# A change to a kernel

A Trainium2 kernel in raw Bass. Each change is traced through the code before it is run; then its result is given, and at the end why.

## The inputs

The reference program's inputs, by name, type and shape:

~~~text
L0_attn_x: float32 [16, 256, 128]
L0_attn_W_in: float32 [128, 512]
L0_attn_conv_w: float32 [4, 1, 256]
L0_attn_conv_b: float32 [256]
L0_attn_W_x: float32 [256, 96]
L0_attn_W_dt: float32 [64, 256]
L0_attn_b_dt: float32 [256]
L0_attn_A_log: float32 [256, 16]
L0_attn_D: float32 [256]
L0_attn_W_out: float32 [256, 128]
L0_ffn_gate_w: float32 [128, 64]
L0_ffn_gate_b: float32 [64]
L0_ffn_w1: float32 [64, 128, 512]
L0_ffn_b1: float32 [64, 512]
L0_ffn_w2: float32 [64, 512, 128]
L0_ffn_b2: float32 [64, 128]
~~~

## The kernel

This version passes the check below. Parts that the changes do not touch are left out, as marked.

~~~python
import concourse.bass as bass
from concourse import mybir
from contextlib import ExitStack
FP = mybir.dt.float32
BF = mybir.dt.bfloat16
I32 = mybir.dt.int32
U32 = mybir.dt.uint32
ALU = mybir.AluOpType
ACT = mybir.ActivationFunctionType
P = 128
T = 4096
D = 128
NI = T // P
E = 64
CAP = 64
H = 512
HC = H // P
K = 3
PAIRS = E // 2
RING = 8
ROUNDS = PAIRS // RING
BS, SEQ = 16, 256
C2 = 2
NS = 16
DTR = 64
KC = 4
CH = 512
NQ = T // CH
EPS = 1e-5
PIECES = [(0, 4), (4, 8), (8, 16), (16, 24), (24, 32)]
OUT_PIECES = [(0, 8), (8, 16), (16, 24), (24, 28), (28, 32)]
PIECE = [next(q for q, (i0, i1) in enumerate(PIECES) if i0 <= 4 * g < i1) for g in range(8)]
class Sems:
    def __init__(self, ctx, nc, prefix):
        self._c, self._nc, self._p, self._d = ctx, nc, prefix, {}
    def again(self, use, totals):
        return Use(self, use, totals)
    def __call__(self, name):
        if name not in self._d:
            self._d[name] = self._c.enter_context(self._nc.semaphore(f"{self._p}_{name}"))
        return self._d[name]
class Use:
    def __init__(self, sems, use, totals):
        self._s, self._u, self._t = sems, use, totals
    def __call__(self, name):
        return self._s(name)
    def at(self, name, value):
        return self._s(name), self._u * self._t[name] + value
LN_TOTALS = dict(stats=NI, meanvar=NI, rstd=13, normed=24, normed_act=8, transposed=8, xT=8)
MOE_TOTALS = dict(logits=4, m8=NI, ix8=NI, ixf=1, mdiff=1, gexp=1, gs=3, V=K, marks=2, mask=2, before=1, offset=1,
                  prefix=1, picked=7, WH=K, WL=1, WL_pool=K - 1, place=K, code=1, code_sb=1, slotcode=1, decode=10, xn_stored=16,
                  zeroed=16 * K, x_psum=PAIRS, xt=PAIRS, h_psum=PAIRS, hs=PAIRS, ht_psum=PAIRS, hb=PAIRS,
                  hT=PAIRS, y_psum=PAIRS, yo=PAIRS, gdiag=K * NI // 4 * 3, sum=8, x=8, x4=K * 8)
def macaron(nc, x_in, W_in, conv_w, conv_b, W_x, W_dt, b_dt, A_log, D_w, W_out,
            gate_w, gate_b, w1, b1, w2, b2, out):
    ctx = ExitStack()
    with ctx:
        def sb(name, shape, dt=FP):
            return ctx.enter_context(nc.sbuf_tensor(name, shape, dt))
        xn_dram = [nc.dram_tensor(f"xn_dram{f}", [T, D], FP).ap() for f in range(2)]
        y_dram = [nc.dram_tensor(f"y_dram{f}", [K * T, D], FP).ap() for f in range(2)]
        X = sb("X", [P, NI, D])
        R1 = sb("R1", [P, 4096])
        R2 = sb("R2", [P, 4096])
        BIG = sb("BIG", [P, 32768])
        ident = sb("ident", [P, P])
        zeros = sb("zeros", [P, 512])
        gw = sb("gw", [P, E])
        gb = sb("gb", [1, E])
        b1T = sb("b1T", [P, PAIRS * HC * 2])
        Win = sb("Win", [P, 2 * C2 * P])
        vrow = sb("vrow", [8, C2 * P])
        vcol = sb("vcol", [P, C2, 8])
        Wx = sb("Wx", [P, C2, DTR + 2 * NS])
        diagD = sb("diagD", [P, C2, P])
        Wdt = sb("Wdt", [DTR, C2 * P])
        Wout = sb("Wout", [P, C2, D])
        An = sb("An", [P, C2, NS])
        sel = sb("sel", [P, 2 * NS], BF)
        state_more = sb("state_more", [P, 2, C2 * CH])
        stack = sb("stack", [P, T], BF)
        st = sb("st", [P, NI, 6])
        mv = sb("mv", [P, NI, 2])
        rstd = sb("rstd", [P, NI])
        rs = sb("rs", [P, 3, NI])
        nmr = sb("nmr", [P, NI])
        gate = sb("gate", [P, NI, K])
        gsum = sb("gsum", [P, NI])
        low = sb("low", [P, K, NI], BF)
        high = sb("high", [P, 1])
        earlier = sb("earlier", [P, P], BF)
        diag_m = sb("diag_m", [P, P], BF)
        ones = sb("ones", [P, E], BF)
        one = sb("one", [1, P])
        ixb = sb("ixb", [P, K, NI], BF)
        ci = sb("ci", [P, PAIRS], I32)
        gtmp = sb("gtmp", [P, 1])
        tok_idx = sb("tok_idx", [P, PAIRS], I32)
        row_idx = sb("row_idx", [P, PAIRS], I32)
        small = stack[:, :].bitcast(FP)
        rows = small[0:E, 0:H]
        m8 = small[:, 640:896].rearrange("p (i k) -> p i k", k=8)
        ix8 = small[:, 896:1152].bitcast(U32).rearrange("p (i k) -> p i k", k=8)
        code_sb = small[:, 1152:1152 + CAP]
        rf = small[:, 1280:1280 + 5 * PAIRS].rearrange("p (m j) -> p m j", m=5)
        XN = R1[:, :].rearrange("p (i d) -> p i d", d=D)
        XT = R2[:, :]
        wbuf = [BIG[:, 2048 * s:2048 * s + 2048] for s in range(RING)]
        wbuf += [R1[:, 2048:4096], state_more[:, :, :].rearrange("p u n -> p (u n)")]
        w1s = [w[:, 0:1024].rearrange("p (a h) -> p a h", a=2) for w in wbuf]
        w2s = [w[:, 1024:2048].rearrange("p (a c d) -> p a c d", a=2, c=HC) for w in wbuf]
        B0 = 2048 * RING
        V = R2[:, 0:3072].bitcast(BF).rearrange("p (k e i) -> p k e i", k=K, i=NI)
        mask = R2[:, 3072:4096].bitcast(BF).rearrange("p (e i) -> p e i", i=NI)
        marks = BIG[:, B0:B0 + 1024].bitcast(BF).rearrange("p (e i) -> p e i", i=NI)
        prefix = BIG[:, B0 + 1024:B0 + 2048].bitcast(BF).rearrange("p (e i) -> p e i", i=NI)
        W = BIG[:, B0 + 2048:B0 + 8192].bitcast(BF)\
            .rearrange("p (k w e i) -> p k w e i", k=K, w=2, i=NI)
        B1 = B0 + 8192
        picked = BIG[:, B1:B1 + 3072].bitcast(BF).rearrange("p (k e i) -> p k e i", k=K, i=NI)
        hs = [BIG[:, B1 + 512 * u:B1 + 512 * u + 512] for u in range(2)]
        hb = [BIG[:, B1 + 1024 + 512 * u:B1 + 1536 + 512 * u] for u in range(2)]
        hT = [BIG[:, B1 + 2048 + 512 * u:B1 + 2560 + 512 * u].rearrange("p (c n) -> p c n", c=HC)
              for u in range(2)]
        xt = [BIG[:, B1 + 3072 + 128 * u:B1 + 3200 + 128 * u] for u in range(2)]
        yo = [BIG[:, B1 + 3328 + 128 * s:B1 + 3456 + 128 * s] for s in range(RING)]
        b2s = [BIG[0:1, B1 + 4352 + 256 * s:B1 + 4608 + 256 * s].rearrange("o (a d) -> o a d", a=2)
               for s in range(RING)]
        B2 = B1 + 4352 + 256 * RING
        iotaE = BIG[:, B2:B2 + 1024].bitcast(BF).rearrange("p (e i) -> p e i", i=NI)
        place = [BIG[:, c:c + 1024].bitcast(BF).rearrange("p (n i) -> p n i", i=NI)
                 for c in (B0, B0 + 1024, B1 + 3072)]
        assert B2 + 1024 <= 32768
        xg = [R1[:, 128 * s:128 * s + 128] for s in range(RING)]
        gdiag = [R2[:, :], BIG[:, B0:B0 + 4096], BIG[:, B0 + 4096:B0 + 8192]]
        YK = BIG[:, 0:K * 4096].rearrange("p (k i d) -> p k i d", k=K, d=D)
        DT, DTU, HH, SG = [BIG[:, 8192 * m:8192 * m + 8192].rearrange("p (h t) -> p h t", h=C2)
                           for m in range(4)]
        cv = BIG[:, 4200:4200 + 2 * C2 * CH].rearrange("p (u h t) -> p u h t", u=2, h=C2)
        ts = R1[0:DTR, 0:2 * CH].rearrange("p (u t) -> p u t", u=2)
        bcr = R1[32:64, 1024:2048].rearrange("p (u t) -> p u t", u=2)
        dA = R1[:, 0:2048].rearrange("p (u h b t) -> p u h b t", u=2, h=C2, b=2)
        prod = R2[:, 0:2048].rearrange("p (u h t) -> p u h t", u=2, h=C2)
        Cs = R2[:, 2048:3072].rearrange("p (u t) -> p u t", u=2)
        AHEAD = 4
        CRED = 2
        ps = ctx.enter_context(nc.psum_tensor("ps", [P, 8, 512], FP))
        L = ps[:, 0:4, :].rearrange("p g (k e) -> p (g k) e", e=E)
        state = [R1[:, 2048:3072], R1[:, 3072:4096], state_more[:, 0, :], state_more[:, 1, :]]
        G = Sems(ctx, nc, "g")
        M = Sems(ctx, nc, "m")
        moe_sems, ln_sems = Sems(ctx, nc, "e"), Sems(ctx, nc, "l")
        F = [moe_sems.again(n, MOE_TOTALS) for n in range(2)]
        LNS = [ln_sems.again(n, LN_TOTALS) for n in range(3)]
        w1v = w1.rearrange("(a j) d h -> j d a h", a=2)
        b2v = b2.rearrange("(a j) d -> j a d", a=2)
        w2v = w2.rearrange("(a j) (p c) d -> j p a (c d)", a=2, c=HC)
        def ln_vector(e, S, before_stats=None):
            for g in range(9):
                for i in range(4 * g, 4 * g + 4) if g < 8 else ():
                    if before_stats:
                        before_stats(i)
                    nc.vector.bn_stats(st[:, i, :], X[:, i, :]).then_inc(S("stats"), 1)
                for i in range(4 * g - 4, 4 * g) if g else ():
                    e.wait_ge(*S.at("stats", i + 1))
                    nc.vector.bn_aggr(mv[:, i, :], st[:, i, :]).then_inc(S("meanvar"), 1)
            n = 0
            def step(instruction):
                nonlocal n
                n += 1
                instruction.then_inc(S("rstd"), 1)
                e.wait_ge(*S.at("rstd", n))
            v, y, z = rs[:, 0, :], rs[:, 1, :], rs[:, 2, :]
            e.wait_ge(*S.at("meanvar", NI))
            step(nc.vector.tensor_scalar(v, mv[:, :, 1], EPS, None, ALU.add))
            step(nc.vector.tensor_single_scalar(z.bitcast(I32), v.bitcast(I32), 1, ALU.arith_shift_right))
            step(nc.vector.tensor_scalar(rstd[:, :].bitcast(I32), z.bitcast(I32), -1.0, float(0x5F3759DF),
                                         ALU.mult, ALU.add))
            for k in range(3):
                step(nc.vector.tensor_tensor(y, rstd[:, :], rstd[:, :], ALU.mult))
                step(nc.vector.scalar_tensor_tensor(out=z, in0=y, scalar=-0.5, in1=v, op0=ALU.mult, op1=ALU.mult))
                step(nc.vector.scalar_tensor_tensor(out=rstd[:, :], in0=z, scalar=1.5, in1=rstd[:, :],
                                                    op0=ALU.add, op1=ALU.mult))
            step(nc.vector.scalar_tensor_tensor(out=nmr[:, :], in0=mv[:, :, 0], scalar=-1.0, in1=rstd[:, :],
                                                op0=ALU.mult, op1=ALU.mult))
            for i in range(NI):
                if i % 4 < 3:
                    nc.vector.tensor_scalar(XN[:, i, :], X[:, i, :], mv[:, i, 0:1], rstd[:, i:i + 1],
                                            ALU.subtract, ALU.mult).then_inc(S("normed"), 1)
        def ln_scalar(e, S):
            e.wait_ge(*S.at("rstd", LN_TOTALS["rstd"]))
            for i in range(3, NI, 4):
                nc.scalar.activation(XN[:, i, :], X[:, i, :], ACT.Identity, bias=nmr[:, i:i + 1],
                                     scale=rstd[:, i:i + 1]).then_inc(S("normed_act"), 1)
        def ln_transpose(e, S, g):
            e.wait_ge(*S.at("normed", 3 * g + 3))
            e.wait_ge(*S.at("normed_act", g + 1))
            if g >= 4:
                e.wait_ge(*S.at("xT", g - 3))
            for k in range(4):
                last = nc.tensor.transpose(ps[:, 4 + g % 4, k * P:(k + 1) * P], XN[:, 4 * g + k, :], ident[:, :])
            last.then_inc(S("transposed"), 1)
        def ln_copy(e, S, g, in_time_order):
            e.wait_ge(*S.at("transposed", g + 1))
            src = ps[:, 4 + g % 4, :].rearrange("d (k p) -> d k p", k=4)
            if in_time_order:
                dst = XT.rearrange("d (p i) -> d i p", i=NI)[:, 4 * g:4 * g + 4, :]
            else:
                dst = XT.rearrange("d (i p) -> d i p", i=NI)[:, 4 * g:4 * g + 4, :]
            nc.scalar.activation(dst, src, ACT.Copy).then_inc(S("xT"), 1)
        EARLY = (2, 3)
        def weights(name, f, r, s):
            if type(r) is int and r == ROUNDS - 1 and s in EARLY:
                b = RING + EARLY.index(s)
                return b, G(f"{name}_{b}"), 16 * (f + 1)
            loads = ROUNDS - (s in EARLY)
            return s, G(f"{name}_{s}"), 16 * (loads * f + r + 1)
        def moe_sync(e, S, f):
            def load_w1(r, s):
                b, loaded, _ = weights("w1", f, r, s)
                e.dma_start(w1s[b], w1v[bass.ds(RING * r + s, 1)].rearrange("o d a h -> (o d) a h"))\
                    .then_inc(loaded, 16)
            def load_w2(r, s):
                b, loaded, _ = weights("w2", f, r, s)
                e.dma_start(wbuf[b][:, 1024:2048].rearrange("p (a h) -> p a h", a=2),
                            w2v[bass.ds(RING * r + s, 1)].rearrange("o p a h -> (o p) a h")).then_inc(loaded, 16)
            def load_b2(r, s):
                e.dma_start(b2s[s], b2v[bass.ds(RING * r + s, 1)]).then_inc(G(f"b2_{s}"), 16)
            def reload_w1(j, s, r):
                if not (type(r) is int and r == ROUNDS - 1 and s in EARLY):
                    e.wait_ge(*S.at("h_psum", j - RING + 1))
                    load_w1(r, s)
            def reload_w2(j, s, r):
                e.wait_ge(*S.at("y_psum", j - RING + 1))
                load_b2(r, s)
                if not (type(r) is int and r == ROUNDS - 1 and s in EARLY):
                    load_w2(r, s)
# ... lines 238 to 243 left out
            load_w2(last, EARLY[1])
            e.wait_ge(*S.at("xn_stored", 16))
            e.wait_ge(*LNS[2 * f].at("transposed", 8))
            load_w1(last, EARLY[0])
# ... lines 248 to 254 left out
            pipeline(e, RING, ROUNDS, [(2, reload_w1), (0, reload_w2)], 1)
            e.wait_ge(*S.at("y_psum", PAIRS))
            for s in range(RING):
                e.wait_ge(G(f"scattered{s}"), 16 * ROUNDS * (f + 1))
# ... lines 259 to 262 left out
        def moe_scalar(e, S, LS, f):
# ... lines 264 to 266 left out
            if f == 0:
                e.wait_ge(G("code"), 5)
            for k in range(K):
                e.wait_ge(*S.at("V", k + 1))
                nc.scalar.activation(W[:, k, 0], V[:, k], ACT.Copy, scale=high[:, 0:1]).then_inc(S("WH"), 1)
            e.wait_ge(*S.at("mdiff", 1))
            nc.scalar.activation(gate[:, :, :], gate[:, :, :], ACT.Exp).then_inc(S("gexp"), 1)
            def xt_copy(j, s, r):
                e.wait_ge(*S.at("x_psum", j + 1))
                if not (type(j) is int and j < 2):
                    e.wait_ge(*S.at("h_psum", j - 1))
                nc.scalar.activation(xt[s % 2], ps[:, 7 * (s % 2), 0:P], ACT.Copy).then_inc(S("xt"), 1)
            def gelu(j, s, r):
                e.wait_ge(*S.at("hb", j + 1))
                if not (type(j) is int and j < 2):
                    e.wait_ge(*S.at("y_psum", j - 1))
                nc.scalar.activation(hT[s % 2].rearrange("p c n -> p (c n)"), hb[s % 2], ACT.Gelu)\
                    .then_inc(S("hT"), 1)
            def gate_diagonals(j, s, r):
                if s % 4 == 3:
                    return
                for k in range(K):
                    nc.scalar.activation(gdiag[k][:, bass.ds(P * j, P)], ident[:, :], ACT.Copy,
                                         scale=gate[:, bass.ds(j, 1), k]).then_inc(S("gdiag"), 1)
# ... lines 291 to 296 left out
        def pipeline(e, ring, rounds, stages, start=0):
            def one(r):
                for s in range(ring):
                    for lead, do in stages:
                        j, slot, rr = ring * r + s + lead, (s + lead) % ring, r + (s + lead) // ring
                        if type(r) is int and not 0 <= j < ring * rounds:
                            continue
                        do(j, slot, rr)
            one(start)
            with e.Fori(start + 1, rounds - 1) as r:
                one(r)
            one(rounds - 1)
        def moe_tensor(e, S, LS, f):
            def logits(g):
                e.wait_ge(*LS.at("xT", 2 * g + 2))
                for k in range(8):
                    i = 8 * g + k
                    last = nc.tensor.matmul(ps[:, g, E * k:E * k + E], XT[:, i * P:i * P + P], gw[:, :],
                                            start=False, stop=(k == 7))
                last.then_inc(S("logits"), 1)
# ... lines 317 to 329 left out
            if f == 0:
                e.wait_ge(G("code"), 5)
            for i in range(NI):
                nc.tensor.matmul(ps[:, 4, 0:E], earlier[:, :], marks[:, :, i], start=(i == 0), stop=False)
            nc.tensor.matmul(ps[:, 4, 0:E], diag_m[:, :], ones[:, :], start=False, stop=True).then_inc(S("before"), 1)
            e.wait_ge(*S.at("WL", 1))
            for k in range(K):
                e.wait_ge(*S.at("WH", k + 1))
                if k:
                    e.wait_ge(*S.at("WL_pool", k))
                e.wait_ge(*S.at("place", k + 1))
                for i in range(NI):
                    last = nc.tensor.matmul(ps[:, 5, 0:CAP], W[:, k].rearrange("p w e i -> p i (w e)")[:, i, :],
                                            place[k][:, :, i], start=(k == 0 and i == 0),
                                            stop=(k == K - 1 and i == NI - 1))
            last.then_inc(S("code"), 1)
            e.wait_ge(*S.at("code_sb", 1))
            for a in range(2):
                last = nc.tensor.matmul(ps[a * CAP:(a + 1) * CAP, 6, 0:2 * PAIRS], code_sb[:, :],
                                        ident[:, :].rearrange("p (w a j) -> p a w j", w=2, a=2)[:, a],
                                        start=True, stop=True)
            last.then_inc(S("slotcode"), 1)
            def later(j):
                return not (type(j) is int and j < 2)
            def t_in(j, s, r):
                e.wait_ge(G(f"gathered{s}"), 16 * (ROUNDS * f + r + 1))
                if later(j):
                    e.wait_ge(*S.at("xt", j - 1))
                nc.tensor.transpose(ps[:, 7 * (s % 2), 0:P], xg[s], ident[:, :]).then_inc(S("x_psum"), 1)
            def mm1(j, s, r):
                e.wait_ge(*S.at("xt", j + 1))
                b, loaded, count = weights("w1", f, r, s)
                e.wait_ge(loaded, count)
                if later(j):
                    e.wait_ge(*S.at("hs", j - 1))
                for a in range(2):
                    last = nc.tensor.matmul(ps[a * CAP:(a + 1) * CAP, 1 + s % 2, :], xt[s % 2][:, a * CAP:(a + 1) * CAP],
                                            w1s[b][:, a, :], start=True, stop=True)
                last.then_inc(S("h_psum"), 1)
            def ht(j, s, r):
                e.wait_ge(*S.at("hs", j + 1))
                if later(j):
                    e.wait_ge(*S.at("hb", j - 1))
                for c in range(HC):
                    last = nc.tensor.transpose(ps[:, 3 + s % 2, c * P:(c + 1) * P],
                                               hs[s % 2].rearrange("n (p c) -> n c p", c=HC)[:, c, :], ident[:, :])
                last.then_inc(S("ht_psum"), 1)
            def mm2(j, s, r):
# ... lines 378 to 383 left out
                for a in range(2):
                    nc.tensor.matmul(ps[a * CAP:(a + 1) * CAP, 5 + s % 2, 0:D], one[:, 0:CAP], b2s[s][:, a, :],
                                     start=True, stop=False)
                for c in range(HC):
                    for a in range(2):
                        last = nc.tensor.matmul(ps[a * CAP:(a + 1) * CAP, 5 + s % 2, 0:D],
                                                hT[s % 2][:, c, a * CAP:(a + 1) * CAP], w2s[b][:, a, c, :],
                                                start=False, stop=(c == HC - 1))
                last.then_inc(S("y_psum"), 1)
            t_in(0, 0, 0)
            t_in(1, 1, 0)
            mm1(0, 0, 0)
            t_in(2, 2, 0)
            mm1(1, 1, 0)
            ht(0, 0, 0)
            pipeline(e, RING, ROUNDS, [(3, t_in), (2, mm1), (1, ht), (0, mm2)])
            e.wait_ge(*S.at("gdiag", MOE_TOTALS["gdiag"]))
            e.wait_ge(*S.at("yo", PAIRS))
            for g in range(8):
                e.wait_ge(G(f"yk{PIECE[g]}"), 16 * K * (f + 1))
                for i in range(4 * g, 4 * g + 3):
                    for k in range(K):
                        last = nc.tensor.matmul(ps[:, g, (i % 4) * P:(i % 4 + 1) * P],
                                                gdiag[k][:, P * i:P * i + P], YK[:, k, i, :],
                                                start=(k == 0), stop=(k == K - 1))
                last.then_inc(S("sum"), 1)
        def moe_vector(e, S, LS, f, before_stats=None):
            ln_vector(e, LS, before_stats)
            for g in range(5):
                for i in range(8 * g - 8, 8 * g) if g else ():
                    e.wait_ge(*S.at("m8", i + 1))
                    nc.vector.max_index(ix8[:, i, :], m8[:, i, :], L[:, i, :]).then_inc(S("ix8"), 1)
                for i in range(8 * g, 8 * g + 8) if g < 4 else ():
                    e.wait_ge(*S.at("logits", g + 1))
                    nc.vector.max(m8[:, i, :], L[:, i, :]).then_inc(S("m8"), 1)
            e.wait_ge(*S.at("ix8", NI))
            nc.vector.tensor_copy(ixb[:, :, :].rearrange("p k i -> p i k"), ix8[:, :, 0:K]).then_inc(S("ixf"), 1)
            nc.vector.tensor_tensor(gate[:, :, :], m8[:, :, 0:K], m8[:, :, 0:1].broadcast_to([P, NI, K]),
                                    ALU.subtract).then_inc(S("mdiff"), 1)
            e.wait_ge(*S.at("ixf", 1))
            e.wait_ge(G("code"), 5 + f)
            for k in range(K):
                nc.vector.tensor_tensor(V[:, k], iotaE, ixb[:, k, :].unsqueeze(1).broadcast_to([P, E, NI]),
                                        ALU.is_equal).then_inc(S("V"), 1)
            for k in range(1, K):
                e.wait_ge(*S.at("V", k + 1))
                if k > 1:
                    e.wait_ge(*S.at("marks", k - 1))
                nc.vector.tensor_tensor(marks, V[:, 0] if k == 1 else marks, V[:, k], ALU.add)\
                    .then_inc(S("marks"), 1)
            nc.vector.tensor_tensor(W[:, 0, 1], V[:, 0], low[:, 0, :].unsqueeze(1).broadcast_to([P, E, NI]),
                                    ALU.mult).then_inc(S("WL"), 1)
            e.wait_ge(*S.at("before", 1))
            nc.vector.scalar_tensor_tensor(out=marks[:, :, 0], in0=ps[:, 4, 0:E], scalar=float(2 * CAP),
                                           in1=marks[:, :, 0], op0=ALU.min, op1=ALU.add).then_inc(S("offset"), 1)
            e.wait_ge(*S.at("offset", 1))
            e.wait_ge(*S.at("mask", 2))
            nc.vector.tensor_tensor_scan(prefix.rearrange("p e i -> p (e i)"), mask.rearrange("p e i -> p (e i)"),
                                         marks.rearrange("p e i -> p (e i)"), 0.0, ALU.mult, ALU.add)\
                .then_inc(S("prefix"), 1)
            e.wait_ge(*S.at("prefix", 1))
            nc.vector.tensor_tensor(picked, V, prefix.unsqueeze(1).broadcast_to([P, K, E, NI]), ALU.mult)\
                .then_inc(S("picked"), 1)
            half = E // 2
            for n in range(6):
                e.wait_ge(*S.at("picked", n + 1))
                nc.vector.tensor_tensor(picked[:, :, 0:half], picked[:, :, 0:half], picked[:, :, half:2 * half],
                                        ALU.add).then_inc(S("picked"), 1)
                half //= 2
            e.wait_ge(*S.at("picked", 7))
            for k in range(K):
                nc.vector.tensor_tensor(place[k], iotaE, picked[:, k, 0:1, :].broadcast_to([P, CAP, NI]),
                                        ALU.is_equal).then_inc(S("place"), 1)
            e.wait_ge(*S.at("gexp", 1))
            nc.vector.reduce_sum(gsum[:, :], gate[:, :, :], axis=mybir.AxisListType.X).then_inc(S("gs"), 1)
            e.wait_ge(*S.at("gs", 1))
            nc.vector.reciprocal(gsum[:, :], gsum[:, :]).then_inc(S("gs"), 1)
            e.wait_ge(*S.at("gs", 2))
            nc.vector.scalar_tensor_tensor(out=gate[:, :, :], in0=gate[:, :, :], scalar=0.5,
                                           in1=gsum[:, :].unsqueeze(2).broadcast_to([P, NI, K]),
                                           op0=ALU.mult, op1=ALU.mult).then_inc(S("gs"), 1)
            n = 0
            def dec(instruction):
                nonlocal n
                n += 1
                instruction.then_inc(S("decode"), 1)
                e.wait_ge(*S.at("decode", n))
            high_part, low_part = ps[:, 6, 0:PAIRS], ps[:, 6, PAIRS:2 * PAIRS]
            k32, base, tok, row, empty = [rf[:, m, :] for m in range(5)]
            e.wait_ge(*S.at("code", 1))
            nc.vector.tensor_copy(code_sb[:, :], ps[:, 5, 0:CAP]).then_inc(S("code_sb"), 1)
            e.wait_ge(*S.at("slotcode", 1))
            dec(nc.vector.tensor_copy(ci[:, :], low_part))
            dec(nc.vector.tensor_single_scalar(ci[:, :], ci[:, :], 32 * K, ALU.bitwise_and))
            dec(nc.vector.tensor_copy(k32, ci[:, :]))
            dec(nc.vector.tensor_scalar(base, high_part, float(NI), float(-NI), ALU.mult, ALU.add))
            dec(nc.vector.tensor_tensor(base, base, low_part, ALU.add))
            dec(nc.vector.tensor_tensor(tok, base, k32, ALU.subtract))
            dec(nc.vector.tensor_scalar(tok_idx[:, :], tok, 0.0, None, ALU.max))
            nc.vector.tensor_scalar(empty, high_part, 0.0, float(2 * K * T), ALU.is_equal, ALU.mult)\
                .then_inc(S("decode"), 1)
            nc.vector.scalar_tensor_tensor(out=row, in0=k32, scalar=float(T // 32), in1=tok,
                                           op0=ALU.mult, op1=ALU.add).then_inc(S("decode"), 1)
            e.wait_ge(*S.at("decode", 9))
            nc.vector.tensor_tensor(row_idx[:, :], row, empty, ALU.add).then_inc(S("decode"), 1)
            def later(j):
                return not (type(j) is int and j < 2)
            def h_copy(j, s, r):
                e.wait_ge(*S.at("h_psum", j + 1))
                if later(j):
                    e.wait_ge(*S.at("ht_psum", j - 1))
                nc.vector.tensor_copy(hs[s % 2], ps[:, 1 + s % 2, :]).then_inc(S("hs"), 1)
            def bias1(j, s, r):
                e.wait_ge(*S.at("ht_psum", j + 1))
                if later(j):
                    e.wait_ge(*S.at("hT", j - 1))
                bias = b1T[:, bass.ds(2 * HC * j, 2 * HC)].unsqueeze(2).broadcast_to([P, 2 * HC, CAP])
                nc.vector.tensor_tensor(hb[s % 2].rearrange("p (c n) -> p c n", n=CAP),
                                        ps[:, 3 + s % 2, :].rearrange("p (c n) -> p c n", n=CAP), bias,
                                        ALU.add).then_inc(S("hb"), 1)
            def y_copy(j, s, r):
                e.wait_ge(*S.at("y_psum", j + 1))
                if f or not (type(r) is int and r == 0):
                    e.wait_ge(G(f"scattered{s}"), 16 * (ROUNDS * f + r))
                nc.vector.tensor_copy(yo[s], ps[:, 5 + s % 2, 0:D]).then_inc(S("yo"), 1)
            h_copy(0, 0, 0)
            h_copy(1, 1, 0)
            bias1(0, 0, 0)
            pipeline(e, RING, ROUNDS, [(2, h_copy), (1, bias1), (0, y_copy)])
        def moe_residual(e, S, f, g):
            i = 4 * g + 3
            e.wait_ge(G(f"yk{PIECE[g]}"), 16 * K * (f + 1))
            for k in range(K):
                if k:
                    e.wait_ge(*S.at("x4", K * g + k))
                nc.vector.scalar_tensor_tensor(out=X[:, i, :], in0=YK[:, k, i, :], scalar=gate[:, i, k:k + 1],
                                               in1=X[:, i, :], op0=ALU.mult, op1=ALU.add).then_inc(S("x4"), 1)
                if k == 0:
                    e.wait_ge(*S.at("sum", g + 1))
                    t = X[:, 4 * g:4 * g + 3, :].rearrange("p i d -> p (i d)")
                    nc.vector.tensor_tensor(t, t, ps[:, g, 0:3 * D], ALU.add).then_inc(S("x"), 1)
        def moe_residual_ahead(e, S, i):
            if i % 4 == 0:
                if i == 0:
                    moe_residual(e, S, 0, 0)
                if i + 4 < NI:
                    moe_residual(e, S, 0, i // 4 + 1)
                e.wait_ge(*S.at("x", i // 4 + 1))
                e.wait_ge(*S.at("x4", K * (i // 4 + 1)))
        def moe_pool(e, S, LS, f):
            e.wait_ge(*LS.at("normed", 24))
            e.wait_ge(*LS.at("normed_act", 8))
            e.dma_start(xn_dram[f].rearrange("(p i) d -> p (i d)", p=P), R1[:, :]).then_inc(S("xn_stored"), 16)
            e.wait_ge(*S.at("logits", 4))
            nc.gpsimd.memset(mask, 1.0).then_inc(S("mask"), 1)
            e.wait_ge(*S.at("mask", 1))
            nc.gpsimd.memset(mask[:, :, 0:1], 0.0).then_inc(S("mask"), 1)
            for k in range(1, K):
                e.wait_ge(*S.at("V", k + 1))
                nc.gpsimd.tensor_tensor(W[:, k, 1], V[:, k], low[:, k, :].unsqueeze(1).broadcast_to([P, E, NI]),
                                        ALU.mult).then_inc(S("WL_pool"), 1)
            e.wait_ge(*S.at("xn_stored", 16))
            e.wait_ge(*S.at("decode", 7))
            def gather(j):
                s = j % RING
                if j >= RING:
                    e.wait_ge(*S.at("x_psum", j - RING + 1))
                nc.gpsimd.indirect_dma_start(
                    xg[s], None, xn_dram[f], bass.IndirectOffsetOnAxis(tok_idx[:, j:j + 1].bitcast(U32), 0),
                    bounds_check=T - 1, oob_is_err=False).then_inc(G(f"gathered{s}"), 16)
            for j in range(RING):
                gather(j)
            e.wait_ge(*S.at("decode", 10))
            if f == 0:
                e.wait_ge(*S.at("zeroed", 16 * K))
            else:
                e.wait_ge(M("zeroed"), 16 * K)
            for j in range(PAIRS):
                s = j % RING
                e.wait_ge(*S.at("yo", j + 1))
                nc.gpsimd.indirect_dma_start(
                    y_dram[f], bass.IndirectOffsetOnAxis(row_idx[:, j:j + 1].bitcast(U32), 0), yo[s], None,
                    bounds_check=K * T - 1, oob_is_err=False).then_inc(G(f"scattered{s}"), 16)
                if j + RING < PAIRS:
                    gather(j + RING)
        def mamba_tensor(e):
            LS = LNS[1]
            e.wait_ge(*F[0].at("x", 8))
            for g in range(8):
                ln_transpose(e, LS, g)
            e.wait_ge(*LS.at("xT", 8))
            def raw(q, u, r):
                e.wait_ge(M("conv"), 2 * (q - 2 + CRED) + 2)
                for m in range(2):
                    last = nc.tensor.matmul(ps[:, 2 * u + m, :], Win[:, m * P:(m + 1) * P],
                                            XT[:, bass.ds(CH * q, CH)], start=True, stop=True)
                last.then_inc(M("raw_psum"), 1)
            def gates(q, u, r):
                e.wait_ge(M("sg"), q - 2 + CRED + 1)
                for m in range(2):
                    last = nc.tensor.matmul(ps[:, 4 + 2 * u + m, :], Win[:, (2 + m) * P:(3 + m) * P],
                                            XT[:, bass.ds(CH * q, CH)], start=True, stop=True)
                last.then_inc(M("gate_psum"), 1)
            pipeline(e, 2, NQ // 2, [(0, raw), (0, gates)])
            def x_proj(q, u, r):
                e.wait_ge(M("h"), q + 1 + CRED)
                e.wait_ge(M("ts"), q - 2 + CRED + 1)
                e.wait_ge(M("rest"), q - 2 + CRED + 1)
                for h in range(C2):
                    last = nc.tensor.matmul(ps[0:DTR + 2 * NS, u, :], Wx[:, h, :], HH[:, h, bass.ds(CH * q, CH)],
                                            start=(h == 0), stop=(h == C2 - 1))
                last.then_inc(M("x_psum"), 1)
            def dt_proj(q, u, r):
                e.wait_ge(M("ts"), q + 1 + CRED)
                e.wait_ge(M("z"), q - 2 + CRED + 1)
                for h in range(C2):
                    last = nc.tensor.matmul(ps[:, 2 + 2 * u + h, :], Wdt[:, h * P:(h + 1) * P], ts[:, u, :],
                                            start=True, stop=True)
                last.then_inc(M("dt_psum"), 1)
            e.wait_ge(M("conv"), 2 * (NQ - 1 + CRED))
            x_proj(0, 0, 0)
            x_proj(1, 1, 0)
            e.wait_ge(M("conv"), 2 * (NQ + CRED))
            e.wait_ge(M("sg"), NQ + CRED)
            pipeline(e, 2, NQ // 2, [(0, dt_proj), (2, x_proj)])
            e.wait_ge(M("z"), NQ + CRED)
            e.wait_ge(M("stack"), NQ + CRED)
            e.wait_ge(M("diagD"), C2)
            def spread_b(q, n):
                step = NS * q + n
                e.wait_ge(M("dbu"), step - 2 + CRED + 1)
                nc.tensor.matmul(ps[:, 2 * (n % 2), :], sel[0:96, n:n + 1].broadcast_to([96, P]), stack[0:96, bass.ds(CH * q, CH)],
                                 start=True, stop=True).then_inc(M("b_psum"), 1)
            def spread_c(q, n):
                step = NS * q + n
                e.wait_ge(M("cs"), step - 2 + CRED + 1)
                nc.tensor.matmul(ps[:, 1 + 2 * (n % 2), :], sel[0:96, NS + n:NS + n + 1].broadcast_to([96, P]), stack[0:96, bass.ds(CH * q, CH)],
                                 start=True, stop=True).then_inc(M("c_psum"), 1)
            def chunk(q, u, last_chunk):
                for n in range(NS):
                    for ahead, spread in ((3, spread_c), (4, spread_b)):
                        if n + ahead < NS:
                            spread(q, n + ahead)
                        elif not last_chunk:
                            spread(q + 1, n + ahead - NS)
                    if n == 0:
                        e.wait_ge(M("y"), q - 2 + CRED + 1)
                        for h in range(C2):
                            nc.tensor.matmul(ps[:, 4 + 2 * u + h, :], diagD[:, h, :], HH[:, h, bass.ds(CH * q, CH)],
                                             start=True, stop=False)
                    e.wait_ge(M("prod"), NS * q + n + 1 + AHEAD)
                    for h in range(C2):
                        last = nc.tensor.matmul(ps[:, 4 + 2 * u + h, :], ident[:, :], prod[:, n % 2, h, :],
# ... lines 637 to 657 left out
        def mamba_scalar(e):
            LS = LNS[1]
            def own_wait():
                e.sem_inc(M("held"), 1)
# ... lines 662 to 664 left out
            def last_tap(q, u, r):
                e.wait_ge(M("raw_psum"), q + 1)
                e.wait_ge(M("h"), q - 2 + CRED + 1)
                for h in range(C2):
                    last = nc.scalar.activation(cv[:, u, h, :], ps[:, 2 * u + h, :], ACT.Identity,
                                                bias=vcol[:, h, 4:5], scale=vcol[:, h, 3:4])
                last.then_inc(M("last_tap"), 1)
            def gate_silu(q, u, r):
                e.wait_ge(M("gate_psum"), q + 1)
                own_wait()
                nc.scalar.activation(SG[:, :, bass.ds(CH * q, CH)], ps[:, 4 + 2 * u:6 + 2 * u, :], ACT.Silu)\
                    .then_inc(M("sg"), 1)
            def h_silu(q, u, r):
                e.wait_ge(M("conv"), 2 * (q + 1 + CRED))
                own_wait()
                nc.scalar.activation(HH[:, :, bass.ds(CH * q, CH)], cv[:, u, :, :], ACT.Silu).then_inc(M("h"), 1)
# ... lines 681 to 683 left out
            def x_parts(q, u, r):
                e.wait_ge(M("x_psum"), q + 1)
                e.wait_ge(M("dt_psum"), q - 2 + CRED + 1)
                nc.scalar.activation(ts[:, u, :], ps[0:DTR, u, :], ACT.Copy).then_inc(M("ts"), 1)
                nc.scalar.activation(stack[0:32, bass.ds(CH * q, CH)], ps[DTR:DTR + 2 * NS, u, :], ACT.Copy)\
                    .then_inc(M("hi"), 1)
            def mid(q, u, r):
                e.wait_ge(M("rest"), q + 1 + CRED)
                own_wait()
                nc.scalar.activation(stack[32:64, bass.ds(CH * q, CH)], bcr[:, u, :], ACT.Copy).then_inc(M("mid"), 1)
            def exponential(q, u, r):
                e.wait_ge(M("minus_abs"), q + 1)
                own_wait()
                t = DTU[:, :, bass.ds(CH * q, CH)]
                nc.scalar.activation(t, t, ACT.Exp).then_inc(M("exp"), 1)
# ... lines 699 to 723 left out
        def mamba_vector(e):
            ln_vector(e, LNS[1], lambda i: moe_residual_ahead(e, F[0], i))
            def conv(q, u, r):
                e.wait_ge(M("last_tap"), q + 1)
                for k in range(KC - 1):
                    back = KC - 1 - k
                    for h in range(C2):
                        o = cv[:, u, h, :].rearrange("p (b t) -> p b t", b=2)[:, :, back:]
                        row = ps[:, 2 * u + h, :].rearrange("p (b t) -> p b t", b=2)[:, :, 0:SEQ - back]
                        if k:
                            e.wait_ge(M("tap"), 2 * C2 * q + C2 * (k - 1) + h + 1)
                        nc.vector.scalar_tensor_tensor(out=o, in0=row, scalar=vcol[:, h, k:k + 1], in1=o,
                                                       op0=ALU.mult, op1=ALU.add)\
                            .then_inc(M("tap" if k < KC - 2 else "conv"), 1)
            pipeline(e, 2, NQ // 2, [(0, conv)])
            def rest(q, u, r):
                e.wait_ge(M("hi"), q + 1)
                e.wait_ge(M("stack"), q - 2 + CRED + 1)
                nc.vector.tensor_tensor(bcr[:, u, :], ps[DTR:DTR + 2 * NS, u, :], stack[0:32, bass.ds(CH * q, CH)],
                                        ALU.subtract).then_inc(M("rest"), 1)
            def z(q, u, r):
                e.wait_ge(M("dt_psum"), q + 1 + CRED)
                for h in range(C2):
                    last = nc.vector.tensor_scalar(DT[:, h, bass.ds(CH * q, CH)], ps[:, 2 + 2 * u + h, :],
                                                   vcol[:, h, 5:6], None, ALU.add)
                last.then_inc(M("z"), 1)
            def minus_abs(q, u, r):
                e.wait_ge(M("z"), q + 1 + CRED)
                t = DT[:, :, bass.ds(CH * q, CH)]
                nc.vector.scalar_tensor_tensor(out=DTU[:, :, bass.ds(CH * q, CH)], in0=t, scalar=-1.0, in1=t,
                                               op0=ALU.mult, op1=ALU.min).then_inc(M("minus_abs"), 1)
            e.wait_ge(M("h"), NQ + CRED)
            rest(0, 0, 0)
# ... lines 757 to 759 left out
            def dt(q):
                e.wait_ge(M("ln"), q + 1)
                t = DT[:, :, bass.ds(CH * q, CH)]
                nc.vector.scalar_tensor_tensor(out=t, in0=t, scalar=0.0, in1=DTU[:, :, bass.ds(CH * q, CH)],
                                               op0=ALU.max, op1=ALU.add).then_inc(M("dt"), 1)
            def dtu(q):
                e.wait_ge(M("dt"), q + 1)
                nc.vector.tensor_tensor(DTU[:, :, bass.ds(CH * q, CH)], DT[:, :, bass.ds(CH * q, CH)],
                                        HH[:, :, bass.ds(CH * q, CH)], ALU.mult).then_inc(M("dtu"), 1)
            def y_out(q, u):
                e.wait_ge(M("summed"), NS * q + NS + CRED)
                t = SG[:, :, bass.ds(CH * q, CH)]
                nc.vector.tensor_tensor(t, ps[:, 4 + 2 * u:6 + 2 * u, :], t, ALU.mult).then_inc(M("y"), 1)
            def times_b(q, n):
                step = NS * q + n
                if n == 0:
                    e.wait_ge(M("dtu"), q + 1)
                e.wait_ge(M("b_psum"), step + 1)
                e.wait_ge(M("prod"), step - AHEAD + AHEAD + 1)
                nc.vector.tensor_tensor(state[n % AHEAD].rearrange("p (h t) -> p h t", h=C2),
                                        DTU[:, :, bass.ds(CH * q, CH)],
                                        ps[:, 2 * (n % 2), :].unsqueeze(1).broadcast_to([P, C2, CH]),
                                        ALU.mult).then_inc(M("dbu"), 1)
            def scan(q, n):
                step = NS * q + n
                e.wait_ge(M("dbu"), step + CRED + 1)
                e.wait_ge(M("dA"), 2 * step + 2)
                nc.vector.tensor_tensor_scan(state[n % AHEAD], dA[:, n % 2].rearrange("p h b t -> p (h b t)"),
                                             state[n % AHEAD], 0.0, ALU.mult, ALU.add).then_inc(M("scanned"), 1)
            def chunk(q, u, first, last, first_two=False):
                for n in range(NS):
                    if n < NS - 1:
                        times_b(q, n + 1)
                    elif not last:
                        times_b(q + 1, 0)
                    scan(q, n)
                    if n == 3 and not first:
                        y_out(q - 1, 1 - u)
                    if n == 9 and not first_two and not last:
                        dtu(q + 1)
# ... lines 800 to 811 left out
        def mamba_residual(e, i):
            def add(g):
                e.wait_ge(M("o_psum"), g + 1)
                t = X[:, 4 * g:4 * g + 4, :].rearrange("p i d -> p (i d)")
                nc.vector.tensor_tensor(t, t, ps[:, g % 2, :], ALU.add).then_inc(M("x"), 1)
            if i % 4 == 0:
                if i == 0:
                    add(0)
                if i + 4 < NI:
                    add(i // 4 + 1)
                e.wait_ge(M("x"), i // 4 + 1)
        def mamba_pool(e):
            def lo(q, u, r):
                e.wait_ge(M("mid"), q + 1)
                nc.gpsimd.tensor_tensor(stack[64:96, bass.ds(CH * q, CH)], bcr[:, u, :],
                                        stack[32:64, bass.ds(CH * q, CH)], ALU.subtract).then_inc(M("stack"), 1)
            lo(0, 0, 0)
            pipeline(e, 2, NQ // 2, [(1, lo)])
# ... lines 830 to 833 left out
            for q in range(3):
                e.wait_ge(M("dt"), q + 1)
                nc.gpsimd.tensor_tensor(DTU[:, :, CH * q:CH * q + CH], DT[:, :, CH * q:CH * q + CH],
                                        HH[:, :, CH * q:CH * q + CH], ALU.mult).then_inc(M("dtu"), 1)
            with e.Fori(0, NQ) as q:
                for n in range(NS):
# ... lines 840 to 843 left out
                    nc.gpsimd.tensor_tensor(prod[:, n % 2], state[n % AHEAD].rearrange("p (h t) -> p h t", h=C2),
                                            Cs[:, n % 2, :].unsqueeze(1).broadcast_to([P, C2, CH]),
                                            ALU.mult).then_inc(M("prod"), 1)
        block = ctx.enter_context(nc.Block())
        @block.sync
# ... lines 849 to 878 left out
        def _(e):
            def expert_numbers():
                nc.gpsimd.iota(iotaE, pattern=[[1, E], [0, NI]], base=0, channel_multiplier=0,
                               allow_small_or_imprecise_dtypes=True).then_inc(G("code"), 1)
            nc.gpsimd.memset(vrow[:, :], 0.0).then_inc(G("vrow0"), 1)
            nc.gpsimd.memset(ident[:, :], 0.0).then_inc(G("id0"), 1)
            nc.gpsimd.memset(zeros[:, :], 0.0).then_inc(G("zeros"), 1)
            e.wait_ge(G("id0"), 1)
            nc.gpsimd.affine_select(out=ident[:, :], in_=ident[:, :], compare_op=ALU.not_equal, fill=1.0, base=0,
                                    pattern=[[-1, P]], channel_multiplier=1).then_inc(G("ident"), 1)
            expert_numbers()
            nc.gpsimd.iota(low[:, :, :], pattern=[[32, K], [1, NI]], base=0, channel_multiplier=0,
                           allow_small_or_imprecise_dtypes=True).then_inc(G("code"), 1)
            nc.gpsimd.iota(high[:, :], pattern=[[0, 1]], base=1, channel_multiplier=1,
                           allow_small_or_imprecise_dtypes=True).then_inc(G("code"), 1)
            nc.gpsimd.memset(earlier[:, :], 1.0).then_inc(G("ones"), 1)
            nc.gpsimd.memset(diag_m[:, :], -1.0).then_inc(G("ones"), 1)
# ... lines 896 to 898 left out
            e.wait_ge(G("one"), 1)
            nc.gpsimd.affine_select(out=earlier[:, :], in_=earlier[:, :], compare_op=ALU.is_gt, fill=0.0, base=0,
                                    pattern=[[1, P]], channel_multiplier=-1).then_inc(G("code"), 1)
            nc.gpsimd.affine_select(out=diag_m[:, :], in_=diag_m[:, :], compare_op=ALU.is_equal, fill=0.0, base=0,
                                    pattern=[[-1, P]], channel_multiplier=1).then_inc(G("code"), 1)
            nc.gpsimd.memset(sel[:, :], 0.0).then_inc(G("sel0"), 1)
            for name in ("sg", "h", "ts", "rest", "z", "dt_psum", "stack", "summed", "dbu",
# ... lines 906 to 911 left out
            for g in range(3):
                e.wait_ge(G("sel"), g)
                part = sel[32 * g:32 * g + 32, :]
                nc.gpsimd.affine_select(out=part, in_=part, compare_op=ALU.not_equal, fill=1.0, base=0,
                                        pattern=[[-1, 2 * NS]], channel_multiplier=1)\
                    .then_inc(G("sel"), 1)
# ... lines 918 to 948 left out
        def _(e):
            moe_vector(e, F[0], LNS[0], 0, lambda i: e.wait_ge(G(f"x{i // 8}"), 16) if i % 8 == 0 else None)
            mamba_vector(e)
            moe_vector(e, F[1], LNS[2], 1, lambda i: mamba_residual(e, i))
            for g in range(8):
                moe_residual(e, F[1], 1, g)
# ... lines 955 to 973 left out
_INS = ['L0_attn_x', 'L0_attn_W_in', 'L0_attn_conv_w', 'L0_attn_conv_b', 'L0_attn_W_x', 'L0_attn_W_dt',
        'L0_attn_b_dt', 'L0_attn_A_log', 'L0_attn_D', 'L0_attn_W_out', 'L0_ffn_gate_w', 'L0_ffn_gate_b',
        'L0_ffn_w1', 'L0_ffn_b1', 'L0_ffn_w2', 'L0_ffn_b2']
_OUTS = [((BS, SEQ, D), 'float32')]
def kernel(**inputs):
# ... lines 979 to 983 left out
    for name in _INS:
        a = _np.ascontiguousarray(inputs[name])
        arrays[f"in_{name}"] = a
        args.append(nc.dram_tensor(f"in_{name}", a.shape, mybir.dt.from_np(a.dtype), kind="ExternalInput").ap())
    for i, (shape, dtype) in enumerate(_OUTS):
        dt = mybir.dt.from_np(_np.dtype(dtype))
        args.append(nc.dram_tensor(f"out_{i}", shape, dt, kind="ExternalOutput").ap())
# ... lines 991 to 994 left out
~~~

## The check

Each version is built for the chip and then run in the instruction-level simulator with its race detector on. The run must end, and the outputs must be finite and agree with the reference within bounds. A version can fail by a data race, a semaphore race, a deadlock, NaN or inf, wrong values, a read of memory that it has not written, or a refusal by the build. The simulator fills memory that was never written with NaN and refuses most reads of bytes that still belong to an earlier tile.

## Change 1, to the kernel above

~~~diff
--- before.py
+++ after.py
@@ -48,7 +48,7 @@
         return self._s(name), self._u * self._t[name] + value
 LN_TOTALS = dict(stats=NI, meanvar=NI, rstd=13, normed=24, normed_act=8, transposed=8, xT=8)
 MOE_TOTALS = dict(logits=4, m8=NI, ix8=NI, ixf=1, mdiff=1, gexp=1, gs=3, V=K, marks=2, mask=2, before=1, offset=1,
-                  prefix=1, picked=7, WH=K, WL=1, WL_pool=K - 1, place=K, code=1, code_sb=1, slotcode=1, decode=10, xn_stored=16,
+                  prefix=1, picked=7, WH=K, WL=1, WL_pool=K - 1, place=K, code=1, code_sb=1, slotcode=1, decode=9, xn_stored=16,
                   zeroed=16 * K, x_psum=PAIRS, xt=PAIRS, h_psum=PAIRS, hs=PAIRS, ht_psum=PAIRS, hb=PAIRS,
                   hT=PAIRS, y_psum=PAIRS, yo=PAIRS, gdiag=K * NI // 4 * 3, sum=8, x=8, x4=K * 8)
 def macaron(nc, x_in, W_in, conv_w, conv_b, W_x, W_dt, b_dt, A_log, D_w, W_out,
@@ -94,6 +94,7 @@
         one = sb("one", [1, P])
         ixb = sb("ixb", [P, K, NI], BF)
         ci = sb("ci", [P, PAIRS], I32)
+        si = sb("si", [P, PAIRS], I32)
         gtmp = sb("gtmp", [P, 1])
         tok_idx = sb("tok_idx", [P, PAIRS], I32)
         row_idx = sb("row_idx", [P, PAIRS], I32)
@@ -469,22 +470,21 @@
                 instruction.then_inc(S("decode"), 1)
                 e.wait_ge(*S.at("decode", n))
             high_part, low_part = ps[:, 6, 0:PAIRS], ps[:, 6, PAIRS:2 * PAIRS]
-            k32, base, tok, row, empty = [rf[:, m, :] for m in range(5)]
-            e.wait_ge(*S.at("code", 1))
-            nc.vector.tensor_copy(code_sb[:, :], ps[:, 5, 0:CAP]).then_inc(S("code_sb"), 1)
+            base, tok, k32, row, empty = [rf[:, m, :] for m in range(5)]
             e.wait_ge(*S.at("slotcode", 1))
             dec(nc.vector.tensor_copy(ci[:, :], low_part))
-            dec(nc.vector.tensor_single_scalar(ci[:, :], ci[:, :], 32 * K, ALU.bitwise_and))
-            dec(nc.vector.tensor_copy(k32, ci[:, :]))
-            dec(nc.vector.tensor_scalar(base, high_part, float(NI), float(-NI), ALU.mult, ALU.add))
-            dec(nc.vector.tensor_tensor(base, base, low_part, ALU.add))
-            dec(nc.vector.tensor_tensor(tok, base, k32, ALU.subtract))
-            dec(nc.vector.tensor_scalar(tok_idx[:, :], tok, 0.0, None, ALU.max))
+            nc.vector.tensor_single_scalar(si[:, :], ci[:, :], NI - 1, ALU.bitwise_and).then_inc(S("decode"), 1)
+            nc.vector.tensor_scalar(base, high_part, float(NI), float(-NI), ALU.mult, ALU.add).then_inc(S("decode"), 1)
+            e.wait_ge(*S.at("decode", 3))
+            nc.vector.tensor_tensor(tok, base, si[:, :], ALU.add).then_inc(S("decode"), 1)
+            nc.vector.tensor_tensor(k32, low_part, si[:, :], ALU.subtract).then_inc(S("decode"), 1)
+            e.wait_ge(*S.at("decode", 4))
+            nc.vector.tensor_scalar(tok_idx[:, :], tok, 0.0, None, ALU.max).then_inc(S("decode"), 1)
             nc.vector.tensor_scalar(empty, high_part, 0.0, float(2 * K * T), ALU.is_equal, ALU.mult)\
                 .then_inc(S("decode"), 1)
-            nc.vector.scalar_tensor_tensor(out=row, in0=k32, scalar=float(T // 32), in1=tok,
+            nc.vector.scalar_tensor_tensor(out=row, in0=k32, scalar=float(T // NI), in1=tok,
                                            op0=ALU.mult, op1=ALU.add).then_inc(S("decode"), 1)
-            e.wait_ge(*S.at("decode", 9))
+            e.wait_ge(*S.at("decode", 8))
             nc.vector.tensor_tensor(row_idx[:, :], row, empty, ALU.add).then_inc(S("decode"), 1)
             def later(j):
                 return not (type(j) is int and j < 2)
@@ -543,7 +543,7 @@
                 nc.gpsimd.tensor_tensor(W[:, k, 1], V[:, k], low[:, k, :].unsqueeze(1).broadcast_to([P, E, NI]),
                                         ALU.mult).then_inc(S("WL_pool"), 1)
             e.wait_ge(*S.at("xn_stored", 16))
-            e.wait_ge(*S.at("decode", 7))
+            e.wait_ge(*S.at("decode", 6))
             def gather(j):
                 s = j % RING
                 if j >= RING:
@@ -553,7 +553,7 @@
                     bounds_check=T - 1, oob_is_err=False).then_inc(G(f"gathered{s}"), 16)
             for j in range(RING):
                 gather(j)
-            e.wait_ge(*S.at("decode", 10))
+            e.wait_ge(*S.at("decode", 9))
             if f == 0:
                 e.wait_ge(*S.at("zeroed", 16 * K))
             else:
~~~

### Trace

1. The diff, hunk by hunk.
 - `MOE_TOTALS`: `decode` goes from 10 to 9. The `code_sb=1` and `slotcode=1` entries stay.
 - A new SBUF tensor `si`, [128, 32] int32, 128 bytes per partition.
 - The decode part of `moe_vector`: the rows of `rf` are renamed. `e.wait_ge(*S.at("code", 1))` and the `code_sb` copy with its increment are deleted. The steps that compute `k32`, `base` and `tok` are rewritten around `si`, and the waits become 3, 4 and 8.
 - `moe_pool`: the wait before the gathers goes from `decode` 7 to 6.
 - `moe_pool`: the wait before the scatters goes from `decode` 10 to 9.

2. Count of `decode`. The increments in the new order are: `ci` 1, `si` 2, `base` 3, `tok` 4, `k32` 5, `tok_idx` 6, `empty` 7, `row` 8, `row_idx` 9. That is nine per use, which agrees with `decode=9`. For f=1 the base is 9, so the waits become 9+3, 9+4 and so on. The pool's wait for 6 covers `tok_idx` and its wait for 9 covers `row_idx`. The counts close.

3. Space and legality of `si`. It adds 128 bytes per partition, which is small. The mask `NI - 1` is 31, and the encoded low part is 32k + i, so `si` is i and `low_part - si` is 32k. Each new instruction takes at most one tensor from PSUM: `tensor_tensor(k32, low_part, si)` has one PSUM input and one SBUF input. The Trainium skill's PSUM page allows at most one PSUM tensor input for a VectorE instruction, so that limit is kept. The outputs are 4-byte types in SBUF.

4. Arithmetic. `base` is 32·high − 32 = 32p, and `tok` is 32p + i. `row` is k32·(4096/32) + tok = k·4096 + tok. Empty slots have high = 0 and give `tok` = −32, which the max clamps to 0, while `empty` adds 2·K·T to the row. These values match the old decode.

5. Is `ci` complete before `si` reads it? `dec` raises `decode` to n=1 and waits for 1, so yes. `e.wait_ge(*S.at("decode", 3))` precedes `tok`, which covers `si` and `base`. The `k32` instruction reads `si` after that same wait.

6. Are `tok` and `k32` complete before their readers? `e.wait_ge(*S.at("decode", 4))` sits after both were issued. It covers `tok`, the fourth increment, so `tok_idx` is ordered. `row` reads `k32`, whose increment is the fifth, and no wait for 5 stands between; only `tok_idx` and `empty` are issued in between. The Trainium skill's VectorE page says that its drain does not make a same-engine read after write safe without a semaphore, although one intervening instruction removed the stale reads measured there. By the semaphores alone this read of `k32` is unordered. It is a possible data race, but whether execution reaches it depends on what precedes it.

7. The deleted block. Its lines were `e.wait_ge(*S.at("code", 1))` and `nc.vector.tensor_copy(code_sb[:, :], ps[:, 5, 0:CAP]).then_inc(S("code_sb"), 1)`. Who else writes `code_sb` or raises `S("code_sb")`? The printed lines hold no other write through the name `code_sb` and no other increment of `S("code_sb")`, and the diff adds none in any engine's function.

8. Could a left-out line provide it? Parts of `moe_scalar`, `moe_tensor` and `moe_vector`'s surroundings are not printed. The hunks show no insertion there, and the line offsets between hunks agree (+1 after `si`, −1 in the decode hunk, 0 at the pool hunks). An unseen line that raised the semaphore would have existed already before the change, next to the vector's increment, and `code_sb=1` counts exactly one increment per use. That one was the deleted copy.

9. Who waits on it? In `moe_tensor`: `last.then_inc(S("code"), 1)`, then `e.wait_ge(*S.at("code_sb", 1))`, and only then the two matmuls with `code_sb[:, :]` and `last.then_inc(S("slotcode"), 1)`. For f=0 the target is 0·1 + 1 = 1 and the semaphore stays at 0. The tensor queue stops there.

10. What the other engines do, f=0.
 - Vector finishes `place` and the three `gs` steps, then reaches `e.wait_ge(*S.at("slotcode", 1))`. The value is 0, because its only increment stands behind the tensor's wait. It stops before `ci`.
 - Pool passes `xn_stored` and stops at `decode` 6, since `decode` is 0. No gather is issued.
 - Scalar, when it comes to `xt_copy(0, ...)`, needs `x_psum` 1, which `t_in` raises on the tensor engine behind its stop.
 - Sync reloads need `h_psum`, which also comes from the tensor engine.
 No engine can raise `code_sb`, so the stop is permanent.

11. Does anything fail before this point? Up to the `place` instructions and the code matmuls all printed lines are as before. The suspect `row` read of step 6 lies behind the vector's `slotcode` wait, so it is never executed. The read of unwritten `code_sb` by the tensor engine lies behind the tensor's own wait, so it is not executed either.

12. Weighing. The missing increment of `code_sb` holds on every schedule and is met in the first MoE use; the unordered `k32` read would come later and is unreachable. The forecast is that the run hangs with PE on `code_sb`, DVE on `slotcode` and Pool on `decode`.

Verdict before the run: it deadlocks (chance of passing: 2 in 100).

### Result

The version deadlocked.

~~~text
DeadlockException: Deadlock detected!
simulate(): machine quiescent with 31 timeline(s) still parked — deadlock:
  core 0 I-104: parked on SemWait { wait: SyncWait { sync_type: semaphore, id: 141, ant_name: Some("e_h_psum"), wait_mode: sem_ge_imm, wait_value: Some(1), wait_reg: None }, receive_overhead_ns: 0 }
  core 0 I-1264: parked on SemWait { wait: SyncWait { sync_type: semaphore, id: 198, ant_name: Some("e_x_psum"), wait_mode: sem_ge_imm, wait_value: Some(1), wait_reg: None }, receive_overhead_ns: 8 }
  core 0 I-2959: parked on SemWait { wait: SyncWait { sync_type: semaphore, id: 242, ant_name: Some("e_slotcode"), wait_mode: sem_ge_imm, wait_value: Some(1), wait_reg: None }, receive_overhead_ns: 7 }
[cut]
~~~

## Trying a fix

Steps 7 to 10 found this fault: with the `code_sb` copy deleted, PE never raises `e_slotcode`, on which I-2959 waits for 1. I-104 (`e_h_psum` 1) and I-1264 (`e_x_psum` 1) need later PE work. The printed message is cut. Step 6's unordered `k32` read needs mending too.

~~~diff
--- before.py
+++ after.py
@@ -472,4 +472,6 @@
             high_part, low_part = ps[:, 6, 0:PAIRS], ps[:, 6, PAIRS:2 * PAIRS]
             base, tok, k32, row, empty = [rf[:, m, :] for m in range(5)]
+            e.wait_ge(*S.at("code", 1))
+            nc.vector.tensor_copy(code_sb[:, :], ps[:, 5, 0:CAP]).then_inc(S("code_sb"), 1)
             e.wait_ge(*S.at("slotcode", 1))
             dec(nc.vector.tensor_copy(ci[:, :], low_part))
@@ -479,5 +481,5 @@
             nc.vector.tensor_tensor(tok, base, si[:, :], ALU.add).then_inc(S("decode"), 1)
             nc.vector.tensor_tensor(k32, low_part, si[:, :], ALU.subtract).then_inc(S("decode"), 1)
-            e.wait_ge(*S.at("decode", 4))
+            e.wait_ge(*S.at("decode", 5))
             nc.vector.tensor_scalar(tok_idx[:, :], tok, 0.0, None, ALU.max).then_inc(S("decode"), 1)
             nc.vector.tensor_scalar(empty, high_part, 0.0, float(2 * K * T), ALU.is_equal, ALU.mult)\
~~~

The restored wait and copy fill `code_sb` and raise its semaphore once per use, so PE can go on to `slotcode`. Waiting for `decode` 5 orders both `tok` and `k32` before their readers, and both increments are issued before that wait. The total stays nine and no space is added. The remaining risk is the mixed int32 and fp32 operands, whose small integers are exact. Chance of passing: 93 in 100.

The patched version passed the check.

The run confirms that the deadlock is gone and the outputs agree; the patched version was not run on a chip. The patch cures the fault. The `decode` 5 hunk was not tested alone, so its need is not proven. It also holds `tok_idx` and `empty` behind `k32`, which neither reads; a separate wait for 5 right before `row` would avoid this.

## Why change 1 failed

The deciding rule comes from the code: a wait whose only increment is gone cannot end. Before the change, the wait on `code` and the `code_sb` copy supplied both the data and the increment ahead of VectorE's own `slotcode` wait. In the old decode block, `dec` waited after each step up to `tok_idx`, so `k32` was complete before `row`. A chip would hang too (not run), which the Trainium skill's page on debugging hangs lists as an unsatisfiable semaphore wait.

The trace in hindsight. The forecast was right, by the real cause. Steps 7 to 10 decided it, and they hold: the deleted increment, the tensor engine's wait on it, and the queues parked behind. Recounted, `decode` rises nine times per use, and in the patched version its waits are 1, 3, 5, 6, 8 and 9. Step 8 argued about left-out lines from the hunk offsets; the repair, which restores the two deleted lines, bears it out. Its other hunk lies behind VectorE's `slotcode` wait, so it could not have ended this deadlock. The printed part of the message does not show the tensor engine's own wait on `code_sb`; that link comes from the code and from the repair. Step 6 named a second possible fault, the read of `k32` by `row` that no semaphore orders. The failing run never reached it, and the patched version waits for 5 before it. Whether the checker would have refused that read alone was not run.

To carry over. When a rewrite deletes an instruction along with its wait, search every other engine for waits on the semaphore that the instruction raised and for readers of the buffer it wrote, before checking the new arithmetic.
